# A change to a kernel

A Trainium2 kernel in raw Bass. Each change is traced through the code before it is run; then its result is given, and at the end why.

## The inputs

From the reference program:

~~~python
kernel_name = 'mk_sandwich_d1_jaxref_r4_3a0c24'
~~~

The reference program's inputs, by name, type and shape:

~~~text
L0_attn_x: float32 [16, 1024, 256]
L0_attn_Wq: float32 [256, 256]
L0_attn_Wk: float32 [256, 256]
L0_attn_Wv: float32 [256, 256]
L0_attn_Wo: float32 [256, 256]
L0_attn_lambda_q1: float32 [8]
L0_attn_lambda_k1: float32 [8]
L0_attn_lambda_q2: float32 [8]
L0_attn_lambda_k2: float32 [8]
L0_attn_subln_g: float32 [16]
L0_ffn_gate_w: float32 [32, 256]
L0_ffn_gate_b: float32 [32]
L0_ffn_w1: float32 [32, 257, 1024]
L0_ffn_w2: float32 [32, 1025, 256]
~~~

## The kernel

This version passes the check below. Parts that the changes do not touch are left out, as marked.

~~~python
import math
from contextlib import ExitStack
import numpy as np
import concourse.bass as bass
from concourse import mybir
F32 = mybir.dt.float32
BF16 = mybir.dt.bfloat16
ALU = mybir.AluOpType
ACT = mybir.ActivationFunctionType
AX = mybir.AxisListType
P = 128
S, D = 1024, 256
HEADS, HD = 16, 8
QKH = 2 * HEADS
VD = 2 * HD
EXPERTS, HIDDEN, TOPK = 32, 1024, 8
TILES = S // P
KC = D // P
HALF = S // 2
# ... lines 20 to 22 left out
QUAD = 4
# ... lines 24 to 26 left out
SCALE = HD ** -0.5
EPS = 1e-5
# ... lines 29 to 47 left out
def hinted(nc, eng, first, end, slot=None):
    head = {} if slot is None else {eng.engine: slot}
    return nc.Fori(first, end, engines=(eng.engine,), hint_back_edge=True, head_slot=head)
class Build:
    def __init__(self, nc, io, batches, ctx):
        self.nc, self.io, self.B = nc, io, batches
        def shared(name, shape):
            return ctx.enter_context(nc.sbuf_tensor(name, shape, F32))
# ... lines 56 to 60 left out
        def scratch(name, shape, dtype):
            return nc.dram_tensor(name, shape, dtype).ap()
# ... lines 63 to 68 left out
        self.x1_scr = scratch("x1", (b * S, D), F32)
        self.pick_scr = scratch("picked", (b * EXPERTS, S), F32)
        self.o_scr = scratch("expert_out", (b * EXPERTS, D), F32)
    def project(self):
        nc, io, B = self.nc, self.io, self.B
        CHUNKS = 2 * KC
        RING = CHUNKS
        pairs = B // 2
        with ExitStack() as ctx:
            def sb(name, shape, dt=F32):
                return ctx.enter_context(nc.sbuf_tensor("pr_" + name, shape, dt))
            def sem(name):
                return ctx.enter_context(nc.semaphore("pr_" + name))
# ... lines 82 to 85 left out
            eps, minus_half, zeros = sb("eps", [P, TILES]), sb("minus_half", [P, TILES]), sb("zeros", [P, TILES])
            x_in = sb("x_in", [P, 2, TILES, D])
            stats, mean_var = sb("stats", [P, TILES, 6]), sb("mean_var", [P, TILES, 2])
            var, rstd = sb("var", [P, TILES]), sb("rstd", [P, TILES])
            shift, bias = sb("shift", [P, TILES]), sb("bias", [P, TILES])
# ... lines 91 to 96 left out
            ps_t = ctx.enter_context(nc.psum_tensor("pr_ps_t", [P, 2, HALF], F32))
            ps_q = ctx.enter_context(nc.psum_tensor("pr_ps_q", [P, 2, S], F32))
            ps_v = ctx.enter_context(nc.psum_tensor("pr_ps_v", [P, 2, 2 * D], F32))
            const_loaded, later_loaded, pool_set = sem("const_loaded"), sem("later_loaded"), sem("pool_set")
            ones_set, stacks_loaded = sem("ones_set"), sem("stacks_loaded")
            x_loaded = [sem("x_loaded0"), sem("x_loaded1")]
            var_done, rstd_done, xn_ready = sem("var_done"), sem("rstd_done"), sem("xn_ready")
# ... lines 104 to 110 left out
            dve_step, pool_step, passed = sem("dve_step"), sem("pool_step"), sem("passed")
# ... lines 112 to 128 left out
            def _(sp):
# ... lines 130 to 154 left out
                def batch(n, u, more):
                    if more:
                        load(n + 3, 1 - u)
                    for ch in range(CHUNKS):
                        scr = self.q_scr if ch < KC else self.k_scr
                        sp.wait_ge(part3_done, CHUNKS * n + ch + 1 + 2)
                        dst = scr[bass.ds(n * QKH, QKH)]
# ... lines 162 to 186 left out
            def _(pool):
# ... lines 188 to 194 left out
                def scale(m):
                    pool.wait_ge(var_done, m + 1)
                    nc.gpsimd.tensor_tensor(var[:], mean_var[:, :, 1], eps[:], ALU.add).then_inc(pool_step, 1)
                    pool.wait_ge(pool_step, 3 * m + 1)
                    if not (isinstance(m, int) and m == 0):
                        pool.wait_ge(xn_ready, m)
                    nc.gpsimd.tensor_tensor(rstd[:], var[:], minus_half[:], ALU.pow).then_inc(pool_step, 1)
                    pool.wait_ge(pool_step, 3 * m + 2)
                    nc.gpsimd.tensor_tensor(shift[:], mean_var[:, :, 0], rstd[:], ALU.mult).then_inc(pool_step, 1)
                    pool.wait_ge(pool_step, 3 * m + 3)
                    nc.gpsimd.tensor_tensor(bias[:], zeros[:], shift[:], ALU.subtract).then_inc(rstd_done, 1)
                def add(c, ch):
# ... lines 207 to 232 left out
            def _(act):
# ... lines 234 to 239 left out
                def normalise(m, u):
# ... lines 241 to 243 left out
                    for t in range(TILES):
                        last = nc.scalar.activation(xn[:, t], x_in[:, u, t], ACT.Identity, bias=bias[:, t:t + 1],
                                                    scale=rstd[:, t:t + 1])
# ... lines 247 to 287 left out
            def _(dve):
# ... lines 289 to 291 left out
                def statistics(m, i, u):
                    dve.wait_ge(x_loaded[u], 16 * (i + 1))
                    if not (isinstance(m, int) and m == 0):
                        dve.wait_ge(var_done, m)
                    for t in range(TILES):
                        last = nc.vector.bn_stats(stats[:, t], x_in[:, u, t])
                    last.then_inc(dve_step, 1)
                    dve.wait_ge(dve_step, m + 1)
                    if not (isinstance(m, int) and m == 0):
                        dve.wait_ge(rstd_done, m)
                    dve.sem_inc(passed, 1)
                    for t in range(TILES):
                        last = nc.vector.bn_aggr(mean_var[:, t], stats[:, t])
                    last.then_inc(var_done, 1)
# ... lines 306 to 310 left out
                def slot(n, i, u, ch, has, more, more2):
# ... lines 312 to 315 left out
                    first, second = (from_odd[:, 0], from_odd[:, 1]) if ch % 2 else (rotated[:, ch // 2, 0],
# ... lines 317 to 337 left out
            def _(pe):
                pe.sem_inc(v_done, 8)
                pe.wait_ge(const_loaded, 16 * CONSTS)
                def transposes(m, banks):
                    pe.wait_ge(xn_ready, m + 1)
                    for j in banks:
                        pe.wait_ge(t_copied, 4 * m + j - 1 + 2)
                        for t in range(4):
                            last = nc.tensor.transpose(ps_t[:, j % 2, t * P:(t + 1) * P],
                                                       xn[:, 4 * (j // KC) + t, (j % KC) * P:(j % KC + 1) * P], ident[:])
                        last.then_inc(t_done, 1)
                def slot(n, i, u, ch, has, more, more2):
# ... lines 350 to 354 left out
                    for half in range(2):
                        for k in range(KC):
                            last = nc.tensor.matmul(
# ... lines 358 to 363 left out
                    for j in range(2):
                        t = 2 * ch + j
                        for k in range(KC):
                            last = nc.tensor.matmul(
# ... lines 368 to 372 left out
    def attend(self):
        nc, io, B = self.nc, self.io, self.B
        quads = B * QKH // QUAD
        BUFS = STACK_BUFS
# ... lines 377 to 384 left out
        TRIES = QUAD * TILES
        SIDE = TRIES // 2
        BLK = 32
        BLOCKS = HALF // BLK
        loops = quads // BUFS - 1
        PE_HEAD, ACT_HEAD, DVE_HEAD = 200, 144, 192
        with ExitStack() as ctx:
            def sb(name, shape, dt=F32):
                return ctx.enter_context(nc.sbuf_tensor("at_" + name, shape, dt))
            def sem(name):
                return ctx.enter_context(nc.semaphore("at_" + name))
# ... lines 396 to 399 left out
            zeros, negated, rest = sb("zeros", [P, BLK]), sb("negated", [P, BLK]), sb("rest", [P, BLK])
# ... lines 401 to 403 left out
            second, both = sb("second", [P, BLOCKS, VD]), sb("both", [P, BLOCKS])
# ... lines 405 to 407 left out
            sixteen_eps, minus_half = sb("sixteen_eps", [P, BLOCKS]), sb("minus_half", [P, BLOCKS])
# ... lines 409 to 412 left out
            ps_m = ctx.enter_context(nc.psum_tensor("at_ps_m", [P, 2, S], F32))
            ps_o = ctx.enter_context(nc.psum_tensor("at_ps_o", [P, HALF], F32))
# ... lines 415 to 423 left out
            max_stored, attn_done, out_done = sem("max_stored"), sem("attn_done"), sem("out_done")
# ... lines 425 to 430 left out
            passed = sem("passed")
# ... lines 432 to 504 left out
            def _(pool):
# ... lines 506 to 525 left out
                def finish(n, base):
# ... lines 527 to 556 left out
                    nc.gpsimd.tensor_tensor(attn_t[:].rearrange("p b s v -> p s b v"),
# ... lines 558 to 560 left out
                                            ALU.mult).then_inc(attn_done, 1)
# ... lines 562 to 578 left out
            def _(act):
                act.wait_ge(lam_dots, 1)
                nc.scalar.activation(lam_exp[:], lam_dot[:], ACT.Exp).then_inc(lam_exps, 1)
                act.sem_inc(exp_done, SLOTS)
                act.sem_inc(sums_read, 1)
                def exponentials(n, u, first, end):
                    for j in range(first, end):
# ... lines 586 to 588 left out
                        nc.scalar.activation(e[:, j % E_BUFS], ps_e[:, bank(u, j)], ACT.Exp,
                                             scale=SCALE).then_inc(exp_done, 1)
                def copy_sums(n, c):
                    act.wait_ge(sums_done, GROUPS * n + TILES * (c + 1) + E_GROUPS)
                    act.wait_ge(crossed_done, 2 * n + 2)
                    nc.scalar.copy(sums[:, c], ps_o[:]).then_inc(sums_read, 1)
# ... lines 595 to 608 left out
            def _(dve):
                nc.vector.memset(largest[:], 0.0).then_inc(largest_set, 1)
                dve.wait_ge(largest_set, 1)
                dve.sem_inc(max_done, 2)
                for u in range(2):
                    dve.sem_inc(out_stored[u], 16 * QUAD)
                def maximum(m, u, j):
                    dve.wait_ge(tries_done, TRIES * m + j + 1)
                    nc.vector.reduce_max(largest[:, u % 2, j // SIDE, j % SIDE:j % SIDE + 1], ps_m[:, j % 2], AX.X).then_inc(max_done, 1)
                def turn_maxima(m, u, c):
                    dve.wait_ge(max_done, TRIES * m + SIDE * (c + 1) + 2)
# ... lines 620 to 625 left out
                def turn_out(n, u):
                    dve.wait_ge(attn_done, n + 1)
                    dve.wait_ge(out_stored[u % 2], 16 * QUAD * ((n + 2 - u % 2) // 2))
                    nc.vector.transpose(out[:, u % 2], attn_t[:].rearrange("p b s v -> p (b s v)")).then_inc(out_done, 1)
# ... lines 630 to 647 left out
                for j in range(2):
                    last = nc.vector.tensor_tensor(lam_prod[:, j], lam_in[:, 2 * j], lam_in[:, 2 * j + 1], ALU.mult)
                last.then_inc(lam_step, 1)
                dve.wait_ge(lam_step, 1)
                nc.vector.reduce_sum(lam_dot[:], lam_prod[:], AX.X).then_inc(lam_dots, 1)
                dve.wait_ge(lam_exps, 1)
                nc.vector.tensor_scalar(neg_lam[:], lam_exp[:, 1:2], lam_exp[:, 0:1], -LAMBDA_INIT, ALU.subtract,
                                        ALU.add).then_inc(lam_done, 1)
# ... lines 656 to 668 left out
            def _(pe):
                pe.sem_inc(sums_done, E_GROUPS)
                for u in range(BUFS):
                    pe.sem_inc(stacks_loaded[u], 16 * STACK_DMAS)
                def score(n, u, j):
                    c, kt, pair, half = j // 32, j // QUAD % TILES, j // 2 % 2, j % 2
# ... lines 675 to 680 left out
                def weighted_sums(i, u, g, columns):
# ... lines 682 to 689 left out
                    first = (0 if c else VD * TILES) + kt
                    for tile in range(QUAD):
                        last = nc.tensor.matmul(
# ... lines 693 to 696 left out
                    if columns.stop == HALF:
                        last.then_inc(sums_done, 1)
                def attempt(m, u, j, half):
# ... lines 700 to 703 left out
                    last = nc.tensor.matmul(ps_m[:, j % 2, half * HALF:(half + 1) * HALF],
# ... lines 705 to 707 left out
                    if half == 1:
                        last.then_inc(tries_done, 1)
# ... lines 710 to 746 left out
    def route(self):
        nc, io, B = self.nc, self.io, self.B
        merged_t = self.merged_t
        TURN = 4
        ROWS = PAIR * EXPERTS
        turns = B // TURN
        BANKS = TILES // 2
        SIDE = TILES // 2
        TRANSPOSES, MERGES = 4, 3
        TURN_USES = TURN * TRANSPOSES + 2 * MERGES
        with ExitStack() as ctx:
            def sb(name, shape, dt=F32):
                return ctx.enter_context(nc.sbuf_tensor("ro_" + name, shape, dt))
            def sem(name):
                return ctx.enter_context(nc.semaphore("ro_" + name))
            ident, wo_in, gain, gate_w, gate_b = self.ident, self.wo_in, self.gain, self.gate_w, self.gate_b
            wo = sb("wo", [P, KC, D])
            eps, minus_half, zeros = sb("eps", [P, TILES]), sb("minus_half", [P, TILES]), sb("zeros", [P, TILES])
# ... lines 765 to 771 left out
            x1 = sb("x1", [P, 2, TILES, D])
# ... lines 773 to 775 left out
            others, picked = sb("others", [ROWS, S]), sb("picked", [ROWS, 2, S])
# ... lines 777 to 781 left out
            ps_t = ctx.enter_context(nc.psum_tensor("ro_ps_t", [P, 2, HALF], F32))
            ps_l = ctx.enter_context(nc.psum_tensor("ro_ps_l", [P, S], F32))
            pool_set, wo_done, first_loaded = sem("pool_set"), sem("wo_done"), sem("first_loaded")
            attn_loaded, x_loaded = [sem("attn_loaded0"), sem("attn_loaded1")], [sem("x_loaded0"), sem("x_loaded1")]
            y_done, y_var_done, y_rstd_done = sem("y_done"), sem("y_var_done"), sem("y_rstd_done")
            z_done, x1_done, x_var_done, x_rstd_done = sem("z_done"), sem("x1_done"), sem("x_var_done"), sem("x_rstd_done")
# ... lines 788 to 793 left out
            passed, pe_passed = sem("passed"), sem("pe_passed")
# ... lines 795 to 815 left out
            def _(sp):
                for u in range(2):
                    sp.dma_start(attn[:, u], self.attn_scr[u * D:(u + 1) * D].rearrange("(k p) s -> p k s", p=P)).then_inc(
                        attn_loaded[u], 16)
                    sp.dma_start(x_in[:, u], x[u]).then_inc(x_loaded[u], 16)
                def one(i, u, y, norm, turn, gate, more=True):
                    n = TURN * i + u
                    if y and more:
                        sp.wait_ge(y_done, BANKS * (n + 1))
                        sp.dma_start(attn[:, u % 2], self.attn_scr[bass.ds((n + 2) * D, D)].rearrange(
                            "(k p) s -> p k s", p=P)).then_inc(attn_loaded[u % 2], 16)
                    if gate and u % 2 == 1:
                        q = 2 * i - 2 + u // 2
                        sp.wait_ge(picked_done, q + 1)
                        sp.dma_start(self.pick_scr[bass.ds(ROWS * q, ROWS)], picked[:, u // 2]).then_inc(
                            picked_stored[u // 2], 16)
                    if y:
                        sp.wait_ge(x1_done, 2 * (n + 1))
                        sp.dma_start(self.x1_scr[bass.ds(n * S, S)].rearrange("(t p) d -> p t d", p=P), x1[:, u % 2]).then_inc(
                            x1_stored[u % 2], 16)
                    if y and more:
                        sp.dma_start(x_in[:, u % 2], x[bass.ds(n + 2, 1)].rearrange("o p t d -> (o p) t d")).then_inc(
                            x_loaded[u % 2], 16)
                def weights_for_experts(j):
                    sp.dma_start(self.w1_first[:, j], io["w1"][j, 0:D, :].rearrange("(k p) h -> p k h", p=P)).then_inc(
                        first_loaded, 16)
                    sp.dma_start(self.w2_first[:, j], io["w2"][j, 0:HIDDEN, :].rearrange("(k p) d -> p k d", p=P)).then_inc(
# ... lines 843 to 860 left out
            def _(pool):
                nc.gpsimd.memset(eps[:], EPS).then_inc(pool_set, 1)
                nc.gpsimd.memset(minus_half[:], -0.5).then_inc(pool_set, 1)
                nc.gpsimd.memset(zeros[:], 0.0).then_inc(pool_set, 1)
                nc.gpsimd.memset(merged_t[:], 0.0).then_inc(pool_set, 1)
                pool.wait_ge(pool_set, 4)
                for u in range(2):
                    pool.sem_inc(x1_stored[u], 16)
                def one(i, u, y, norm, turn, gate):
                    n = TURN * i + u
                    steps = 7 * n - 1 if norm else 0
                    def scale(side, links):
                        tiles = slice(side * SIDE, (side + 1) * SIDE)
                        pool.wait_ge(y_var_done, 2 * n + side + 1)
                        nc.gpsimd.tensor_tensor(y_var[:, tiles], y_mv[:, tiles, 1], eps[:, tiles], ALU.add).then_inc(pool_step, 1)
                        pool.wait_ge(pool_step, links + 1)
                        nc.gpsimd.tensor_tensor(y_rstd[:, tiles], y_var[:, tiles], minus_half[:, tiles], ALU.pow).then_inc(
                            pool_step, 1)
                        pool.wait_ge(pool_step, links + 2)
                        nc.gpsimd.tensor_tensor(y_shift[:, tiles], y_mv[:, tiles, 0], y_rstd[:, tiles], ALU.mult).then_inc(
                            pool_step, 1)
                        pool.wait_ge(pool_step, links + 3)
                        nc.gpsimd.tensor_tensor(y_bias[:, tiles], zeros[:, tiles], y_shift[:, tiles], ALU.subtract).then_inc(
                            y_rstd_done, 1)
# ... lines 885 to 887 left out
                    if norm:
                        pool.wait_ge(x_var_done, n)
                        nc.gpsimd.tensor_tensor(x_var[:], x_mv[:, :, 1], eps[:], ALU.add).then_inc(pool_step, 1)
                        pool.wait_ge(pool_step, steps + 1)
                        nc.gpsimd.tensor_tensor(x_rstd[:], x_var[:], minus_half[:], ALU.pow).then_inc(x_rstd_done, 1)
                        steps = steps + 1
                    if y:
                        scale(1, steps)
                        pool.wait_ge(x_loaded[u % 2], 16 * (2 * i + u // 2 + 1))
                        for side in range(2):
                            tiles = slice(side * SIDE, (side + 1) * SIDE)
                            pool.wait_ge(z_done, 2 * n + side + 1 + 2)
                            nc.gpsimd.tensor_tensor(x1[:, u % 2, tiles], x1[:, u % 2, tiles], x_in[:, u % 2, tiles],
                                                    ALU.add).then_inc(x1_done, 1)
                rounds(pool, one)
            @block.scalar
            def _(act):
                act.wait_ge(pool_set, 4)
                act.sem_inc(t_copied, 2)
                act.sem_inc(z_done, 2)
                def one(i, u, y, norm, turn, gate):
# ... lines 909 to 912 left out
                    def norm_y(side):
                        act.wait_ge(y_rstd_done, 2 * n + side + 1)
                        for t in range(side * SIDE, (side + 1) * SIDE):
                            out = nc.scalar.activation(x1[:, u % 2, t], ps_y[:, t], ACT.Identity, bias=y_bias[:, t:t + 1],
                                                       scale=y_rstd[:, t:t + 1])
                        out.then_inc(z_done, 1)
# ... lines 919 to 921 left out
                    if turn:
                        if not (isinstance(i, int) and i == 0):
# ... lines 924 to 933 left out
                    if merge:
                        act.wait_ge(t_done, use + end + 2)
                        nc.scalar.copy(merged[:], ps_t[0:ROWS, bank(i, u, end + 1), 0:D]).then_inc(t_copied, 1)
                        act.wait_ge(t_done, use + end + 3)
                        nc.scalar.copy(merged_t[:, :, :, bass.ds(PAIR * q, PAIR)],
                                       ps_t[:, bank(i, u, end + 2), 0:KC * ROWS].rearrange(
                                           "p (k b e) -> p k e b", k=KC, b=PAIR)).then_inc(t_copied, 1)
                    if gate and u % 2 == 0:
                        act.wait_ge(max_done, q + 1)
                        nc.scalar.activation(weights[:], logits[:], ACT.Exp, bias=neg_max[:], accum_out=total[:]).then_inc(
# ... lines 944 to 946 left out
            def _(dve):
                nc.vector.tensor_scalar(wo[:].rearrange("p k n -> p (k n)"), wo_in[:].rearrange("p k n -> p (k n)"),
                                        gain[:], math.sqrt(VD) * (1.0 - LAMBDA_INIT), ALU.mult, ALU.mult).then_inc(wo_done, 1)
                for j in range(2):
                    dve.sem_inc(picked_stored[j], 16)
                def one(i, u, y, norm, turn, gate):
# ... lines 953 to 955 left out
                    def y_statistics(side):
                        for bank in range(side * BANKS // 2, (side + 1) * BANKS // 2):
                            dve.wait_ge(y_done, BANKS * n + bank + 1)
                            for t in (2 * bank, 2 * bank + 1):
                                out = nc.vector.bn_stats(y_stats[:, t], ps_y[:, t])
                        out.then_inc(y_step, 1)
                        dve.wait_ge(y_step, 2 * n + side + 1)
                        dve.sem_inc(passed, 1)
                        for t in range(side * SIDE, (side + 1) * SIDE):
                            out = nc.vector.bn_aggr(y_mv[:, t], y_stats[:, t])
# ... lines 966 to 968 left out
                    if gate and u % 2 == 1:
# ... lines 970 to 977 left out
                        nc.vector.scalar_tensor_tensor(out=picked[:, u // 2], in0=others[:], scalar=inv_total[:],
                                                       in1=weights[:], op0=ALU.mult, op1=ALU.mult).then_inc(picked_done, 1)
                    if norm:
                        for side in range(2):
                            dve.wait_ge(x1_done, 2 * (n - 1) + side + 1)
                            for t in range(side * SIDE, (side + 1) * SIDE):
                                out = nc.vector.bn_stats(x_stats[:, t], x1[:, b, t])
                        out.then_inc(x_step, 1)
                        dve.wait_ge(x_step, n)
                        dve.sem_inc(passed, 1)
                        for t in range(TILES):
                            out = nc.vector.bn_aggr(x_mv[:, t], x_stats[:, t])
# ... lines 990 to 992 left out
                    if gate and u % 2 == 0:
                        dve.wait_ge(logits_done, q + 1)
                        nc.vector.tensor_scalar(logits[:], ps_l[0:ROWS], gate_b[:], None, ALU.add).then_inc(logits_read, 1)
                        dve.wait_ge(logits_read, q + 1)
                        dve.sem_inc(passed, 1)
                        nc.vector.max(out=top[:], in_=logits[:]).then_inc(gate_step, 1)
                        dve.wait_ge(gate_step, 4 * q + 1)
                        nc.vector.tensor_scalar(neg_max[:], top[:, 0:1], -1.0, None, ALU.mult).then_inc(max_done, 1)
                    if norm:
# ... lines 1002 to 1004 left out
                        for t in range(TILES):
                            out = nc.vector.tensor_scalar(xn[:, (u - 1) % TURN, t], x1[:, b, t], x_mv[:, t, 0:1],
                                                          x_rstd[:, t:t + 1], ALU.subtract, ALU.mult)
# ... lines 1008 to 1010 left out
            def _(pe):
                pe.wait_ge(wo_done, 1)
                def one(i, u, y, norm, turn, gate):
# ... lines 1014 to 1018 left out
                    def project(banks):
                        for bank in banks:
                            pe.wait_ge(z_done, 2 * n + bank // 2 + 1)
# ... lines 1022 to 1025 left out
                            out.then_inc(y_done, 1)
# ... lines 1027 to 1029 left out
                    if turn:
                        pe.wait_ge(xn_done, n - 1)
                        for j in range(TRANSPOSES):
                            pe.wait_ge(t_copied, use + j + 1)
                            for t in range(SIDE):
                                out = nc.tensor.transpose(ring[j][:, t * P:(t + 1) * P],
                                                          xn[:, (u - 2) % TURN, SIDE * (j // KC) + t, (j % KC) * P:(j % KC + 1) * P],
                                                          ident[:])
                            out.then_inc(t_done, 1)
                    if merge:
                        pe.wait_ge(picked_done, q + 1)
                        pe.wait_ge(t_copied, use + end + 1)
                        pe.sem_inc(pe_passed, 1)
                        for t in range(TILES):
                            out = nc.tensor.transpose(ring[end][:, t * ROWS:(t + 1) * ROWS],
                                                      picked[:, (u - 1) // 2, t * P:(t + 1) * P], ident[0:ROWS, 0:ROWS])
                        out.then_inc(t_done, 1)
                    if turn and u % 2 == 1:
                        pe.wait_ge(t_copied, use + TRANSPOSES + 2)
                        if not (isinstance(i, int) and i == 0):
                            pe.wait_ge(logits_read, 2 * i - 1 + u // 2)
                        for half in range(2):
                            for k in range(KC):
                                for j in range(PAIR):
                                    out = nc.tensor.matmul(
                                        ps_l[j * EXPERTS:(j + 1) * EXPERTS, half * HALF:(half + 1) * HALF], gate_w[:, k],
                                        xn_t[:, j, k, half * HALF:(half + 1) * HALF], start=(k == 0), stop=(k == KC - 1),
                                        tile_position=(0, 32 * j))
                        out.then_inc(logits_done, 1)
                    if merge:
                        pe.wait_ge(t_copied, use + end + 1 + 2)
                        for t in range(TILES):
                            for j in range(PAIR):
                                out = nc.tensor.matmul(ring[end + 1][j * EXPERTS:(j + 1) * EXPERTS, 0:D],
                                                       picked_t[:, t, j * EXPERTS:(j + 1) * EXPERTS],
# ... lines 1065 to 1067 left out
                    if merge:
                        pe.wait_ge(t_copied, use + end + 2 + 2)
                        pe.sem_inc(pe_passed, 1)
                        for k in range(KC):
                            out = nc.tensor.transpose(ring[end + 2][:, k * ROWS:(k + 1) * ROWS], merged[:, k * P:(k + 1) * P],
                                                      ident[0:ROWS, 0:ROWS])
                        out.then_inc(t_done, 1)
                rounds(pe, one)
    def experts(self):
        nc, io, B = self.nc, self.io, self.B
        merged_t = self.merged_t
        quads = EXPERTS // 4
        JC = HIDDEN // P
        with ExitStack() as ctx:
            def sb(name, shape, dt=F32):
                return ctx.enter_context(nc.sbuf_tensor("ex_" + name, shape, dt))
            def sem(name):
                return ctx.enter_context(nc.semaphore("ex_" + name))
            ident, one_hot, b1, b2 = self.ident, self.one_hot, self.b1, self.b2
            w1 = [self.w1_first, sb("w1_second", [P, 4, KC, HIDDEN])]
# ... lines 1088 to 1094 stand in the diff
            x1_loaded = sem("x1_loaded")
            w1_loaded, w2_loaded = [sem("w1_loaded0"), sem("w1_loaded1")], [sem("w2_loaded0"), sem("w2_loaded1")]
# ... lines 1097 to 1102 stand in the diff
                def load(q, u):
                    sp.wait_ge(h_done, q - 1 + 2)
                    for j in range(4):
                        sp.dma_start(w1[u][:, j], io["w1"][bass.ds(4 * q + j, 1), 0:D, :].rearrange(
                            "o (k p) h -> (o p) k h", p=P)).then_inc(w1_loaded[u], 16)
                    sp.wait_ge(o_done, q - 1 + 2)
                    for j in range(4):
                        sp.dma_start(w2[u][:, j], io["w2"][bass.ds(4 * q + j, 1), 0:HIDDEN, :].rearrange(
                            "o (k p) d -> (o p) k d", p=P)).then_inc(w2_loaded[u], 16)
                load(1, 1)
                with hinted(nc, sp, 1, quads // 2) as i:
# ... lines 1114 to 1120 stand in the diff
            def _(pool):
                with hinted(nc, pool, 0, quads // 2) as i:
                    for u in range(2):
                        q = 2 * i + u
                        pool.wait_ge(o_done, q - 1 + 2)
                        nc.gpsimd.tensor_copy(tokens[:, u], merged_t[:, :, bass.ds(4 * q, 4), :]).then_inc(staged, 1)
                        nc.gpsimd.tensor_copy(own[:, u], one_hot[:, bass.ds(4 * q, 4), :]).then_inc(staged, 1)
            @block.scalar
            def _(act):
                for u in range(2):
                    act.sem_inc(stored[u], 64)
                out_rows = self.o_scr.rearrange("(b e) d -> e b d", e=EXPERTS)
                with hinted(nc, act, 0, quads // 2) as i:
                    for u in range(2):
                        q = 2 * i + u
                        act.wait_ge(h_done, q + 1 + 2)
                        act.wait_ge(t_done, q + 1)
                        nc.scalar.activation(hidden[:], ps_h[:], ACT.Gelu).then_inc(gelu_done, 1)
                        act.wait_ge(o_copied, q + 1 + 1)
                        for j in range(4):
                            act.dma_start(out_rows[bass.ds(4 * q + j, 1)].rearrange("o b d -> (o b) d"),
                                          out[32 * j:32 * j + B, u]).then_inc(stored[u], 16)
                for u in range(2):
                    act.wait_ge(stored[u], 64 * (quads // 2) + 64)
            @block.vector
            def _(dve):
                dve.sem_inc(o_copied, 1)
                with hinted(nc, dve, 0, quads // 2) as i:
                    for u in range(2):
                        q = 2 * i + u
                        dve.wait_ge(t_done, q + 1 + 1)
                        dve.wait_ge(o_done, q + 2)
# ... lines 1153 to 1159 stand in the diff
                pe.sem_inc(o_done, 2)
                pe.sem_inc(t_done, 1)
                pe.sem_inc(w1_loaded[0], 64)
                pe.sem_inc(w2_loaded[0], 64)
                with hinted(nc, pe, 0, quads // 2) as i:
                    for u in range(2):
                        q = 2 * i + u
                        pe.wait_ge(staged, 2 * (q + 1))
                        pe.wait_ge(w1_loaded[u], 64 * (i + 1))
                        for half in range(2):
                            cols = slice(half * HALF, (half + 1) * HALF)
                            for k in range(KC + 1):
                                for j in range(4):
                                    out_j = ps_h[32 * j:32 * j + 32, cols]
                                    if k < KC:
                                        last = nc.tensor.matmul(out_j, tokens[:, u, k, j], w1[u][:, j, k, cols],
                                                                start=(k == 0), stop=False, tile_position=(0, 32 * j))
                                    else:
                                        last = nc.tensor.matmul(out_j, own[:, u, j], b1[:, cols], start=False, stop=True,
                                                                tile_position=(0, 32 * j))
                        last.then_inc(h_done, 1)
                        pe.wait_ge(gelu_done, q + 1)
                        for k in range(JC):
                            last = nc.tensor.transpose(ps_t[:, k], hidden[:, k * P:(k + 1) * P], ident[:])
                        last.then_inc(t_done, 1)
                        pe.wait_ge(t_copied, q + 1)
                        pe.wait_ge(w2_loaded[u], 64 * (i + 1))
                        pe.wait_ge(o_copied, q + 1)
                        for k in range(JC + 1):
                            for j in range(4):
                                out_j = ps_o[32 * j:32 * j + 32, 0:D]
                                if k < JC:
                                    last = nc.tensor.matmul(out_j, hidden_t[:, k, 32 * j:32 * j + 32], w2[u][:, j, k],
                                                            start=(k == 0), stop=False, tile_position=(0, 32 * j))
                                else:
                                    last = nc.tensor.matmul(out_j, own[:, u, j], b2[:], start=False, stop=True,
                                                            tile_position=(0, 32 * j))
                        last.then_inc(o_done, 1)
    def scatter(self):
        nc, io, B = self.nc, self.io, self.B
        BUFS = 4
        RING = 4
        SIDE = TILES // 2
        with ExitStack() as ctx:
            def sb(name, shape, dt=F32):
# ... lines 1205 to 1253 stand in the diff
                if turns > 1:
                    with hinted(nc, sp, 0, turns - 1) as i:
                        for u in range(BUFS):
                            store(BUFS * i + u, u)
                            load(BUFS * (i + 1) + u, u)
                            load_x1(BUFS * (i + 1) + u, u)
                for u in range(BUFS):
                    store(B - BUFS + u, u)
                for u in range(BUFS):
# ... lines 1263 to 1298 stand in the diff
                    for k in range(UNITS):
# ... lines 1300 to 1346 stand in the diff
        b = Build(nc, io, batches, ctx)
        with (nc.sbuf_tensor("q_stack", [P, STACK_BUFS, 2, 2, S], BF16) as b.q_stack,
              nc.sbuf_tensor("k_stack", [P, STACK_BUFS, 2, 2, S], BF16) as b.k_stack):
            b.project()
            b.attend()
        with (nc.sbuf_tensor("merged_t", [P, KC, EXPERTS, 32], F32) as b.merged_t,
              nc.sbuf_tensor("w1_first", [P, 4, KC, HIDDEN], F32) as b.w1_first,
              nc.sbuf_tensor("w2_first", [P, 4, HIDDEN // P, D], F32) as b.w2_first):
            b.route()
            with nc.sbuf_tensor("x1_ring", [P, 4, TILES, D], F32) as b.x1_ring:
                b.experts()
                b.scatter()
def constants():
    pos = np.arange(S, dtype=np.float32)[:, None]
    freq = np.float32(1.0) / np.float32(THETA) ** (np.float32(2.0) * np.arange(HD // 2, dtype=np.float32) / np.float32(HD))
    angle = (pos * freq).astype(np.float64)
    cos, sin = np.cos(angle).T, np.sin(angle).T
    return {
# ... lines 1365 to 1367 left out
        "one_hot": np.repeat(np.eye(EXPERTS, dtype=np.float32)[:, :, None], 32, axis=2),
# ... lines 1369 to 1373 left out
def kernel(**inputs):
# ... lines 1375 to 1377 left out
    for short in ("Wq", "Wk"):
        heads = arrays[short].reshape(D, QKH, HALF_HD, 2)
        arrays[short] = np.ascontiguousarray(heads.transpose(0, 3, 1, 2).reshape(D, D))
# ... lines 1381 to 1383 left out
    io = {name: nc.dram_tensor(f"in_{name}", a.shape, mybir.dt.from_np(a.dtype), kind="ExternalInput").ap()
          for name, a in arrays.items()}
    batches = arrays["x"].shape[0]
    io["out"] = nc.dram_tensor("out", (batches, S, D), F32, kind="ExternalOutput").ap()
    build(nc, io, batches)
    result = run_bass_kernel_spmd(nc, [{f"in_{name}": a for name, a in arrays.items()}], core_ids=[0])
    return result.results[0]["out"]
~~~

## The check

Each version is built for the chip and then run in the instruction-level simulator with its race detector on. The run must end, and the outputs must be finite and agree with the reference within bounds. A version can fail by a data race, a semaphore race, a deadlock, NaN or inf, wrong values, a read of memory that it has not written, or a refusal by the build. The simulator fills memory that was never written with NaN and refuses most reads of bytes that still belong to an earlier tile.

## Change 1, to the kernel above

~~~diff
--- before.py
+++ after.py
@@ -1088,7 +1088,7 @@
             w2 = [self.w2_first, sb("w2_second", [P, 4, JC, D])]
             tokens, own = sb("tokens", [P, 2, KC, 4, 32]), sb("own", [EXPERTS, 2, 4, 32])
             hidden, hidden_t = sb("hidden", [P, HIDDEN]), sb("hidden_t", [P, JC, P])
-            out = sb("out", [P, 2, D])
+            out, row_sum = sb("out", [P, 2, D]), sb("row_sum", [P, 1])
             ps_h = ctx.enter_context(nc.psum_tensor("ex_ps_h", [P, HIDDEN], F32))
             ps_t = ctx.enter_context(nc.psum_tensor("ex_ps_t", [P, JC, P], F32))
             ps_o = ctx.enter_context(nc.psum_tensor("ex_ps_o", [P, HALF], F32))
@@ -1097,6 +1097,7 @@
             staged, h_done, gelu_done, t_done, t_copied = (sem("staged"), sem("h_done"), sem("gelu_done"), sem("t_done"),
                                                            sem("t_copied"))
             o_done, o_copied, stored = sem("o_done"), sem("o_copied"), [sem("stored0"), sem("stored1")]
+            sum_done = sem("sum_done")
             block = ctx.enter_context(nc.Block())
             @block.sync
             def _(sp):
@@ -1114,7 +1115,7 @@
                     for u in range(2):
                         load(2 * i + u, u)
                 for n in range(4):
-                    sp.dma_start(self.x1_ring[:, n], self.x1_scr[n * S:(n + 1) * S].rearrange("(t p) d -> p t d", p=P)).then_inc(
+                    sp.dma_start(self.x1_ring[:, n], self.x1_scr[n * S:(n + 1) * S].rearrange("(p t) d -> p t d", p=P)).then_inc(
                         x1_loaded, 16)
                 sp.wait_ge(x1_loaded, 64)
             @block.gpsimd
@@ -1153,7 +1154,10 @@
                         nc.vector.tensor_copy(hidden_t[:], ps_t[:]).then_inc(t_copied, 1)
                         dve.wait_ge(o_done, q + 1 + 2)
                         dve.wait_ge(stored[u], 64 * i + 64)
-                        nc.vector.tensor_copy(out[:, u], ps_o[:, 0:D]).then_inc(o_copied, 1)
+                        nc.vector.reduce_sum(row_sum[:], ps_o[:, 0:D], AX.X).then_inc(sum_done, 1)
+                        dve.wait_ge(sum_done, q + 1)
+                        nc.vector.scalar_tensor_tensor(out=out[:, u], in0=row_sum[:].to_broadcast([P, D]), scalar=-1.0 / D,
+                                                       in1=ps_o[:, 0:D], op0=ALU.mult, op1=ALU.add).then_inc(o_copied, 1)
             @block.tensor
             def _(pe):
                 pe.sem_inc(h_done, 2)
@@ -1205,49 +1209,37 @@
                 return ctx.enter_context(nc.sbuf_tensor("sc_" + name, shape, dt))
             def sem(name):
                 return ctx.enter_context(nc.semaphore("sc_" + name))
-            eps, minus_half, zeros = sb("eps", [P, SIDE]), sb("minus_half", [P, SIDE]), sb("zeros", [P, SIDE])
-            picked, expert_out = sb("picked", [P, BUFS, S]), sb("expert_out", [P, BUFS, D])
+            minus_half, zeros = sb("minus_half", [P, SIDE]), sb("zeros", [P, 1])
+            picked, expert_out = sb("picked", [EXPERTS, BUFS, S]), sb("expert_out", [EXPERTS, BUFS, D])
             x1 = self.x1_ring
-            stats, mean_var = sb("stats", [P, SIDE, 6]), sb("mean_var", [P, RING, SIDE, 2])
-            var, rstd = sb("var", [P, SIDE]), sb("rstd", [P, RING, SIDE])
-            shift, bias = sb("shift", [P, SIDE]), sb("bias", [P, RING, SIDE])
+            stats, mean_var = sb("stats", [P, 2, SIDE, 6]), sb("mean_var", [P, 2, SIDE, 2])
+            var, rstd = sb("var", [P, 2, SIDE]), sb("rstd", [P, RING, SIDE])
             out = sb("out", [P, BUFS, TILES, D])
             ps = ctx.enter_context(nc.psum_tensor("sc_ps", [P, RING, SIDE, D], F32))
-            pool_set, cleared = sem("pool_set"), [sem("cleared0"), sem("cleared1")]
+            pool_set = sem("pool_set")
             loaded = [sem(f"loaded{u}") for u in range(BUFS)]
             x1_loaded = [sem(f"x1_loaded{u}") for u in range(BUFS)]
-            y_done, var_done, rstd_done, z_done = sem("y_done"), sem("var_done"), sem("rstd_done"), sem("z_done")
-            out_done = [sem("out_done0"), sem("out_done1")]
+            y_done, stats_done, mean_done, var_done = sem("y_done"), sem("stats_done"), sem("mean_done"), sem("var_done")
+            rstd_done, z_done, added, applied = sem("rstd_done"), sem("z_done"), sem("added"), sem("applied")
             stored = [sem(f"stored{u}") for u in range(BUFS)]
-            dve_step, pool_step, passed = sem("dve_step"), sem("pool_step"), sem("passed")
-            dst = io["out"].rearrange("b (t p) d -> b p t d", p=P)
+            sp_passed, pool_passed, pe_passed, act_passed, dve_passed = sem("sp_passed"), sem("pool_passed"), sem("pe_passed"), sem("act_passed"), sem("dve_passed")
+            dst = io["out"].rearrange("b (p t) d -> b p t d", p=P)
             turns = B // BUFS
             UNITS = 2 * BUFS
-            LEAD = 2
+            LAST = SIDE - 1
             block = ctx.enter_context(nc.Block())
-            def ahead(eng, first, second):
-                for k in range(LEAD):
-                    first(k, k)
-                if turns > 1:
-                    with hinted(nc, eng, 0, turns - 1) as i:
-                        for k in range(UNITS):
-                            first(UNITS * i + k + LEAD, (k + LEAD) % UNITS)
-                            second(i, k)
-                for k in range(UNITS):
-                    if k + LEAD < UNITS:
-                        first(UNITS * (turns - 1) + k + LEAD, k + LEAD)
-                    second(turns - 1, k)
             @block.sync
             def _(sp):
                 def load(n, u):
-                    sp.dma_start(picked[0:EXPERTS, u], self.pick_scr[bass.ds(n * EXPERTS, EXPERTS)]).then_inc(loaded[u], 16)
-                    sp.dma_start(expert_out[0:EXPERTS, u], self.o_scr[bass.ds(n * EXPERTS, EXPERTS)]).then_inc(loaded[u], 16)
+                    sp.dma_start(picked[:, u], self.pick_scr[bass.ds(n * EXPERTS, EXPERTS)]).then_inc(loaded[u], 16)
+                    sp.dma_start(expert_out[:, u], self.o_scr[bass.ds(n * EXPERTS, EXPERTS)]).then_inc(loaded[u], 16)
                 def load_x1(n, u):
-                    sp.dma_start(x1[:, u], self.x1_scr[bass.ds(n * S, S)].rearrange("(t p) d -> p t d", p=P)).then_inc(
+                    sp.dma_start(x1[:, u], self.x1_scr[bass.ds(n * S, S)].rearrange("(p t) d -> p t d", p=P)).then_inc(
                         x1_loaded[u], 16)
                 def store(n, u):
-                    for half in range(2):
-                        sp.wait_ge(out_done[half], 2 * (n + 1))
+                    sp.wait_ge(added, 2 * (n + 1))
+                    sp.sem_inc(sp_passed, 1)
+                    sp.wait_ge(applied, 2 * (n + 1) + RING)
                     sp.dma_start(dst[bass.ds(n, 1)].rearrange("o p t d -> (o p) t d"), out[:, u]).then_inc(stored[u], 16)
                 for u in range(BUFS):
                     load(u, u)
@@ -1263,36 +1255,36 @@
                     sp.wait_ge(stored[u], 16 * (turns + 1))
             @block.gpsimd
             def _(pool):
-                nc.gpsimd.memset(eps[:], EPS).then_inc(pool_set, 1)
                 nc.gpsimd.memset(minus_half[:], -0.5).then_inc(pool_set, 1)
                 nc.gpsimd.memset(zeros[:], 0.0).then_inc(pool_set, 1)
-                pool.wait_ge(pool_set, 3)
-                nc.gpsimd.memset(expert_out[P // 2:P], 0.0).then_inc(cleared[1], 1)
-                nc.gpsimd.memset(picked[P // 2:P], 0.0).then_inc(cleared[1], 1)
-                pool.wait_ge(cleared[1], 2)
+                pool.wait_ge(pool_set, 2)
+                for u in range(BUFS):
+                    pool.sem_inc(x1_loaded[u], 16)
                 def scale(m, k):
-                    r = k % RING
                     pool.wait_ge(var_done, m + 1)
-                    nc.gpsimd.tensor_tensor(var[:], mean_var[:, r, :, 1], eps[:], ALU.add).then_inc(pool_step, 1)
-                    pool.wait_ge(pool_step, 3 * m + 1)
-                    nc.gpsimd.tensor_tensor(rstd[:, r], var[:], minus_half[:], ALU.pow).then_inc(pool_step, 1)
-                    pool.wait_ge(pool_step, 3 * m + 2)
-                    nc.gpsimd.tensor_tensor(shift[:], mean_var[:, r, :, 0], rstd[:, r], ALU.mult).then_inc(pool_step, 1)
-                    pool.wait_ge(pool_step, 3 * m + 3)
-                    nc.gpsimd.tensor_tensor(bias[:, r], zeros[:], shift[:], ALU.subtract).then_inc(rstd_done, 1)
-                def residual(i, k):
-                    m, u, t = UNITS * i + k, k // 2, k % 2 * SIDE
-                    if k % 2 == 0:
-                        pool.wait_ge(x1_loaded[u], 16 * (i + 1))
+                    nc.gpsimd.tensor_tensor(rstd[:, k % RING], var[:, k % 2], minus_half[:], ALU.pow).then_inc(rstd_done, 1)
+                def residual(m, i, k):
+                    u, t0 = k // 2, k % 2 * SIDE
+                    pool.wait_ge(x1_loaded[u], 16 * (i + 1))
+                    pool.sem_inc(pool_passed, 1)
                     pool.wait_ge(z_done, m + 1 + RING)
-                    nc.gpsimd.tensor_tensor(out[:, u, t], out[:, u, t], x1[:, u, t], ALU.add).then_inc(
-                        out_done[0], 1)
-                ahead(pool, scale, residual)
+                    tiles = slice(t0, t0 + LAST)
+                    nc.gpsimd.tensor_tensor(out[:, u, tiles], out[:, u, tiles], x1[:, u, tiles], ALU.add).then_inc(added, 1)
+                def unit(i, k, first=False):
+                    m = UNITS * i + k
+                    scale(m, k)
+                    if not first:
+                        residual(m - 1, i - (k == 0), (k - 1) % UNITS)
+                for k in range(UNITS):
+                    unit(0, k, k == 0)
+                if turns > 1:
+                    with hinted(nc, pool, 1, turns) as i:
+                        for k in range(UNITS):
+                            unit(i, k)
+                residual(UNITS * turns - 1, turns - 1, UNITS - 1)
             @block.scalar
             def _(act):
-                act.sem_inc(z_done, RING)
-                for u in range(BUFS):
-                    act.sem_inc(x1_loaded[u], 16)
+                act.wait_ge(pool_set, 2)
                 for u in range(BUFS):
                     act.sem_inc(stored[u], 16)
                 with hinted(nc, act, 0, turns) as i:
@@ -1300,47 +1292,74 @@
                         m, u, t0 = UNITS * i + k, k // 2, k % 2 * SIDE
                         act.wait_ge(rstd_done, m + 1)
                         if k % 2 == 0:
+                            act.sem_inc(act_passed, 1)
                             act.wait_ge(stored[u], 16 * i + 16)
-                        for t in range(SIDE):
+                        for t in range(LAST):
                             last = nc.scalar.activation(out[:, u, t0 + t], ps[:, k % RING, t], ACT.Identity,
-                                                        bias=bias[:, k % RING, t:t + 1], scale=rstd[:, k % RING, t:t + 1])
+                                                        bias=zeros[:], scale=rstd[:, k % RING, t:t + 1])
                         last.then_inc(z_done, 1)
             @block.vector
             def _(dve):
-                nc.vector.memset(expert_out[EXPERTS:P // 2], 0.0).then_inc(cleared[0], 1)
-                nc.vector.memset(picked[EXPERTS:P // 2], 0.0).then_inc(cleared[0], 1)
-                def statistics(m, k):
-                    if not (isinstance(m, int) and m == 0):
-                        dve.wait_ge(var_done, m)
+                def statistics(m, k, tiles):
+                    for t in tiles:
+                        dve.wait_ge(y_done, SIDE * m + t + 1)
+                        last = nc.vector.bn_stats(stats[:, k % 2, t], ps[:, k % RING, t])
+                    if tiles[-1] == LAST:
+                        last.then_inc(stats_done, 1)
+                def mean(m, k):
+                    dve.wait_ge(stats_done, m + 1)
                     for t in range(SIDE):
-                        dve.wait_ge(y_done, SIDE * m + t + 2 - t % 2)
-                        last = nc.vector.bn_stats(stats[:, t], ps[:, k % RING, t])
-                    last.then_inc(dve_step, 1)
-                    dve.wait_ge(dve_step, m + 1)
-                    dve.sem_inc(passed, 1)
-                    for t in range(SIDE):
-                        last = nc.vector.bn_aggr(mean_var[:, k % RING, t], stats[:, t])
-                    last.then_inc(var_done, 1)
-                def residual(i, k):
-                    m, u, t = UNITS * i + k, k // 2, k % 2 * SIDE + 1
-                    if k % 2 == 0:
-                        dve.wait_ge(x1_loaded[u], 16 * (i + 1))
-                    dve.wait_ge(z_done, m + 1 + RING)
-                    nc.vector.tensor_tensor(out[:, u, t:t + 3], out[:, u, t:t + 3], x1[:, u, t:t + 3], ALU.add).then_inc(
-                        out_done[1], 1)
-                ahead(dve, statistics, residual)
+                        last = nc.vector.bn_aggr(mean_var[:, k % 2, t], stats[:, k % 2, t])
+                    last.then_inc(mean_done, 1)
+                def variance(m, k):
+                    dve.wait_ge(mean_done, m + 1)
+                    nc.vector.tensor_scalar(var[:, k % 2], mean_var[:, k % 2, :, 1], EPS, None, ALU.add).then_inc(var_done, 1)
+                def apply(m, i, k):
+                    u, t = k // 2, k % 2 * SIDE + LAST
+                    dve.wait_ge(rstd_done, m + 1)
+                    dve.sem_inc(dve_passed, 1)
+                    dve.wait_ge(x1_loaded[u], 16 * (i + 1))
+                    dve.sem_inc(dve_passed, 1)
+                    dve.wait_ge(stored[u], 16 * i + 16)
+                    nc.vector.scalar_tensor_tensor(out=out[:, u, t], in0=ps[:, k % RING, LAST],
+                                                   scalar=rstd[:, k % RING, LAST:LAST + 1], in1=x1[:, u, t],
+                                                   op0=ALU.mult, op1=ALU.add).then_inc(applied, 1)
+                def unit(i, k, before=2):
+                    m = UNITS * i + k
+                    if before > 0:
+                        mean(m - 1, k - 1)
+                    statistics(m, k, (0, 1))
+                    if before > 0:
+                        variance(m - 1, k - 1)
+                    statistics(m, k, (2, 3))
+                    if before > 1:
+                        apply(m - 2, i - (k < 2), (k - 2) % UNITS)
+                for k in range(UNITS):
+                    unit(0, k, k)
+                if turns > 1:
+                    with hinted(nc, dve, 1, turns) as i:
+                        for k in range(UNITS):
+                            unit(i, k)
+                m = UNITS * turns - 1
+                mean(m, UNITS - 1)
+                apply(m - 1, turns - 1, UNITS - 2)
+                variance(m, UNITS - 1)
+                apply(m, turns - 1, UNITS - 1)
             @block.tensor
             def _(pe):
-                for j in range(2):
-                    pe.wait_ge(cleared[j], 2)
+                pe.sem_inc(z_done, RING)
+                pe.sem_inc(applied, RING)
                 with hinted(nc, pe, 0, turns) as i:
                     for k in range(UNITS):
                         m, u, t0 = UNITS * i + k, k // 2, k % 2 * SIDE
                         if k % 2 == 0:
                             pe.wait_ge(loaded[u], 32 * (i + 1))
                         pe.wait_ge(z_done, m + 1)
+                        pe.sem_inc(pe_passed, 1)
+                        pe.wait_ge(applied, m + 1)
                         for t in range(SIDE):
-                            nc.tensor.matmul(ps[:, k % RING, t], picked[:, u, (t0 + t) * P:(t0 + t + 1) * P],
+                            nc.tensor.matmul(ps[:, k % RING, t],
+                                             picked[:, u].rearrange("e (p t) -> e t p", t=TILES)[:, t0 + t],
                                              expert_out[:, u], start=True, stop=True).then_inc(y_done, 1)
 def build(nc, io, batches):
     with ExitStack() as ctx:
~~~

### Trace

1. The hunks, in order.
 - Experts allocation: adds `row_sum` [P, 1], fp32, SBUF.
 - Experts semaphores: adds `sum_done`.
 - Experts sync: the preload of `x1_ring` goes from `(t p)` to `(p t)`.
 - Experts vector: the copy out of `ps_o` becomes a `reduce_sum` plus a `scalar_tensor_tensor`.
 - Scatter allocation: `picked` and `expert_out` shrink to 32 partitions; `stats`, `mean_var` and `var` get two slots; `shift`, `bias`, `eps` and `cleared` go; new semaphores; `dst` becomes `(p t)`.
 - Scatter sync: `load_x1` is `(p t)`; `store` waits on `added` and `applied`.
 - Scatter gpsimd: only the power, and the residual on three tiles.
 - Scatter scalar: tiles 0 to 2 of a unit.
 - Scatter vector: per-tile statistics, mean, variance, and `apply` on tile 3.
 - Scatter tensor: waits on `z_done` and `applied`; strided stationary operand.

2. Experts vector. `reduce_sum(row_sum, ps_o[:, 0:D])` is followed by `dve.wait_ge(sum_done, q + 1)`, so the read of `row_sum` is ordered. The second instruction has one PSUM input, `ps_o`, and one SBUF input. Is `row_sum` rewritten for q+1 before it is read for q? The rewrite waits `o_done >= q + 1 + 3`. The tensor engine gives that only after its `o_copied >= q + 2`, which the q read increments. Closed.

3. Does centring give the right result? Each row becomes ps_o - sum/D. The product with `picked` is linear in those rows, so every y row has mean near zero and the same variance. `scale=rstd`, `bias=zeros[:]` then matches (y - mean) * rstd. Closed up to rounding.

4. Token order. The scratch rows are still written by route as before. `picked` viewed as `e (p t) -> e t p` at tile 5 takes columns 8p+5. x1 slot [p, 5] holds row 8p+5 in both the preload and `load_x1`, and `dst` stores it at 8p+5. The three agree. The contraction now covers exactly the 32 loaded partitions, so the removed clears and `cleared` waits have no remaining reader.

5. Vector loop indices. Prologue: unit 0 does only statistics, unit 1 adds mean and variance of 0, unit 2 adds `apply(0, 0, 0)`, and unit 7 applies 5. Loop i=1, k=0: m=8, `mean(7, -1)` picks slot -1 % 2 = 1, the slot of unit 7; `apply(6, 0, 6)` uses u=3. With k=1, `apply(7, 0, 7)`. The tail does mean of the last, apply of the last but one, variance, and apply of the last. Every unit is handled once.

6. Slot reuse. `var[:, 0]` for m=2 is written in unit 3; its previous reader is the power of unit 0. `apply(0)` in unit 2 already waited `rstd_done >= 1`. `mean_var` for m=2 is covered by the same wait, through `var_done`. `stats` for m=2 is written in unit 2; `mean(0)` read it, and `variance(0)` in unit 1 waited `mean_done >= 1`. `rstd` slot 0 for m=4 follows `y_done` of unit 4, which follows `z_done >= 5` and `applied >= 5`, both reached only when unit 0 is consumed. Closed.

7. Seeds. `z_done` and `applied` start at 4 from the tensor queue before any unit can reach ACT or DVE. `x1_loaded[u]` gets 16 from the pool; the first DMA on it follows a store needing `added` and `applied` of both units, hence both earlier waits on 16. `stored[u]` gets 16 from ACT; turn 0 stores come only after `applied`. No different increment meets these waits.

8. Could the engines block in a ring? `apply(m-2)` in unit m needs the power of m-2. That needs `variance(m-2)`, issued in unit m-1, and on the pool only `residual(m-4)` stands before it. PE for unit m needs unit m-4 consumed. For unit 8, `stored[0] >= 32` needs units 0 and 1 only. No cycle.

9. PSUM banks. `ps` is [P, 4, 4, 256] fp32: 4 KiB per ring slot, 1 KiB per tile. Slot 0 is banks 0 and 1: tiles 0 and 1 in bank 0, tiles 2 and 3 in bank 1. The removed wait was `SIDE * m + t + 2 - t % 2`, giving 2, 2, 4, 4 for m=0. The new one is `dve.wait_ge(y_done, SIDE * m + t + 1)`, giving 1, 2, 3, 4.

10. What orders `bn_stats` of tile 0 against the matmul of tile 1? The tensor engine issues four matmuls, each with `.then_inc(y_done, 1)` and no wait between. After the first, `y_done` is 1 and DVE starts reading `ps[:, 0, 0]` in bank 0 while the second matmul writes `ps[:, 0, 1]`, also bank 0, on all 128 partitions. The bytes are disjoint, but the Trainium skill's page "PSUM — Partial Sum Buffer" states that two engines on one bank and quadrant at once raise a collision, whatever the addresses, with no arbitration. The same recurs for tile 2 against the matmul of tile 3 in bank 1. For m=1 the values are 5 and 6 in bank 2. Nothing orders either pair.

11. A second sharing. After `rstd_done >= m + 1`, ACT reads tiles 0 to 2 and DVE `apply` reads tile 3. Tiles 2 and 3 share a bank, and neither engine waits for the other: ACT waits `stored`, DVE waits `x1_loaded` and `stored`. The same page counts read against read as a collision. The pair in step 10 comes in the first unit, directly behind the first matmul.

12. Remaining places. ACT, pool and DVE write disjoint `out` tiles (0 to 2, then 3), apart from the pool's in-place add, which waits for `z_done`. `store` waits for both parties: n=0 needs `added >= 2` and `applied >= 6`. `zeros` and `minus_half` are set before ACT passes `pool_set >= 2`. Both close.

13. Weighing. Arithmetic, layout, slots and semaphore counts hold. The first fault met is the bank sharing of step 10, in scatter's first unit; step 11 is behind it. The forecast is a PSUM bank conflict. The remaining doubt is whether disjoint bytes within a bank are counted by the detector.

Verdict before the run: it fails with a data race (chance of passing: 30 in 100).

### Result

The version failed with a data race.

~~~text
PsumBankConflict: PSUM bank conflict (core 0): DVE READ(sc_ps) and the earlier PE WRITE(sc_ps) both use PSUM bank 0, partitions 0-31, and nothing orders them: the earlier instruction is PE instruction #33842 and engine DVE is only synchronized with PE instructions through #33841.
Prior Instruction I-13241 :  PE Matmult out=[dt.float32@sc_ps_set+256:[[4096, 128], [1, 256]]] in=[dt.float32@sc_expert_out_set:[[1024, 32], [1, 256]], dt.float32@sc_picked_set+1:[[4096, 32], [8, 128]]] start_tensor_calc=True stop_tensor_calc=True tile_size=(32, 128) tile_position=(0, 0)  update:S[sc_y_done]++1
Current Instruction I-12763 : DVE BNStats wait:S[sc_y_done]>=1 out=[dt.float32@sc_stats_set:[[48, 128], [1, 6]]] in=[dt.float32@sc_ps_set:[[4096, 128], [1, 256]]] 
~~~

## Trying a fix

Step 10 found this fault: `bn_stats` of tile 0 passes at `y_done >= 1` while the matmul writing `sc_ps` at +256, PE #33842, is unordered in bank 0. The old pairwise count is needed. Step 11's sharing of tiles 2 and 3 needs `apply` behind `z_done`.

~~~diff
--- before.py
+++ after.py
@@ -1303,5 +1303,5 @@
                 def statistics(m, k, tiles):
                     for t in tiles:
-                        dve.wait_ge(y_done, SIDE * m + t + 1)
+                        dve.wait_ge(y_done, SIDE * m + t + 2 - t % 2)
                         last = nc.vector.bn_stats(stats[:, k % 2, t], ps[:, k % RING, t])
                     if tiles[-1] == LAST:
@@ -1317,5 +1317,5 @@
                 def apply(m, i, k):
                     u, t = k // 2, k % 2 * SIDE + LAST
-                    dve.wait_ge(rstd_done, m + 1)
+                    dve.wait_ge(z_done, m + 1 + RING)
                     dve.sem_inc(dve_passed, 1)
                     dve.wait_ge(x1_loaded[u], 16 * (i + 1))
~~~

Counts 2, 2, 4, 4 put both matmuls of a bank before either read. `z_done >= m + 5` puts ACT's read of tile 2 before DVE's read of tile 3, and it carries `rstd_done` through ACT's own wait. The new risk is a ring: beyond the `rstd_done` that `apply` already waited for, ACT for unit 8 needs only the store of units 0 and 1, applied long before, so none appears. A fault hidden behind the first one remains possible. Chance of passing: 84 in 100.

The patched version passed the check.

The pass confirms that the patched version leaves nothing the checker reports; it was not run on a chip. The patch cures the fault by adding order where two engines share a bank. It gives up the per-tile start of `bn_stats` and the overlap of `apply` with ACT's three tiles, two of which lie in the unit's other bank. The `z_done` hunk was not tested alone, so its need is not proven by a run.

## Why change 1 failed

The deciding rule is in the message and in the Trainium skill's "PSUM — Partial Sum Buffer": different engines on one bank and quadrant must be ordered, even at disjoint addresses. Before the change, `SIDE * m + t + 2 - t % 2` made each read wait for both writers of its bank. Two readers on different engines fall under the same rule by that page.

A chip would meet the fault when the two accesses overlap in time (not run): the skill reports an error status and mostly wrong data for colliding readers.

The trace in hindsight. Step 10 decided it, with the old and new wait values set out in step 9; it gives the same wait, tiles and bank as the message. Steps 9 and 10 hold. The doubt in step 13, whether disjoint bytes in one bank count, is settled: the checker counts them for a PE write and a DVE read. Step 11's sharing, ACT and DVE reading tiles 2 and 3, is ordered in the patched version, where `apply` waits for `z_done`; no run shows it alone.

To carry over. When a wait on a counter of matmuls is made finer, map each tile to its 2 KiB PSUM bank and check that the new value covers every matmul that may still be writing that bank in the quadrants that are read. When a unit's tiles are split between ACT and DVE, check whether the split falls inside a bank and, if it does, whether a wait orders the two engines where they touch the same quadrant of it.
